# A change to a kernel

A Trainium2 kernel in raw Bass. Each change is traced through the code before it is run; then its result is given, and at the end why.

## The inputs

The reference program's inputs, by name, type and shape:

~~~text
L0_attn_hidden_state: float32 [8, 256, 128]
L0_attn_attention_mask: int32 [4, 256]
L0_attn_w_q: float32 [128, 128]
L0_attn_w_k: float32 [128, 128]
L0_attn_w_v: float32 [128, 128]
L0_attn_w_o: float32 [128, 128]
L0_ffn_ln1_g: float32 [128]
L0_ffn_ln1_b: float32 [128]
L0_ffn_attn_w: float32 [128, 128]
L0_ffn_ln2_g: float32 [128]
L0_ffn_ln2_b: float32 [128]
L0_ffn_gate_w: float32 [8, 128]
L0_ffn_gate_proj: float32 [8, 512, 128]
L0_ffn_up_proj: float32 [8, 512, 128]
L0_ffn_down_proj: float32 [8, 128, 512]
~~~

## The kernel

This version passes the check below. Parts that the changes do not touch are left out, as marked.

~~~python
from contextlib import ExitStack
import concourse.bass as bass
from concourse import mybir
P = 128
F32 = mybir.dt.float32
BF16 = mybir.dt.bfloat16
U32 = mybir.dt.uint32
I32 = mybir.dt.int32
ALU = mybir.AluOpType
ACT = mybir.ActivationFunctionType
AX = mybir.AxisListType
EPS = 1e-5
# ... lines 13 to 18 left out
EXPERTS = 8
# ... lines 20 to 22 left out
ROW = 132
C_IDENT, C_UPPER, C_ONES, C_IOTA, C_REGION, C_DEST = 0, 128, 256, 384, 400, 416
C_LOWER, C_STEP, C_TILE, C_PAD, C_SHARE, C_END = 424, 488, 504, 544, 676, 684
# ... lines 26 to 41 left out
def block_kernel(nc, x, wqk, wv, wo, attn_w, gate_w, norms, gate_up, down, consts, out):
    NB, S, D = x.shape
    QT = S // P
    NT = NB * QT
    TOKENS = NB * S
    INTER = down.shape[1] // EXPERTS
    IC = INTER // P
    REGION = TOKENS + P
    TILES = -(-(TOP * TOKENS + EXPERTS * (P - 1)) // P)
# ... lines 51 to 57 stand in the diff
    ys = nc.dram_tensor("routed_results", [TOP * TOKENS, D], F32, kind="Internal").ap()
    ctx = ExitStack()
    with ctx:
        def sb(name, shape, dt=F32):
            return ctx.enter_context(nc.sbuf_tensor(name, shape, dt))
        def bank(name):
            return ctx.enter_context(nc.psum_tensor(name, [P, 512], F32))
        def sem(name):
            return ctx.enter_context(nc.semaphore(name))
        cst = sb("cst", [P, C_END])
        ident = cst[:, C_IDENT:C_IDENT + P]
        iota8 = cst[:, C_IOTA:C_IOTA + 16].rearrange("p (t e) -> p t e", e=EXPERTS)
        region_base = cst[:, C_REGION:C_REGION + 16]
        ident_b = sb("ident_b", [P, P], BF16)
        upper_b = sb("upper_b", [P, P], BF16)
        ones_b = sb("ones_b", [P, P], BF16)
        neg_half = sb("neg_half", [P, NT])
        table_loaded = sb("table_loaded", [P, 1])
        neg_one = sb("neg_one", [P, QT])
        neg_mean = sb("neg_mean", [P, NT])
        neg_mean_y, neg_mean_z, neg_mean_h = sb("neg_mean_y", [P, QT]), sb("neg_mean_z", [P, QT]), sb("neg_mean_h", [P, QT])
        wqk_sb = sb("wqk_sb", [P, 2, P])
        wv_sb = sb("wv_sb", [P, P])
        wo_sb = sb("wo_sb", [P, P])
        attn_w_sb = sb("attn_w_sb", [P, P])
        gate_w_sb = sb("gate_w_sb", [P, EXPERTS])
        norms_sb = sb("norms_sb", [P, 4])
        x_sb = sb("x_sb", [P, NT, D])
        x2_sb = sb("x2_sb", [P, NT, D])
        h_sb = sb("h_sb", [P, NT, D])
# ... lines 88 to 92 left out
        xn = sb("xn", [P, QT, D])
        xnT = sb("xnT", [P, 2, S])
        parts = sb("parts", [P, 2, 2, PARTS, S], BF16)
        rest1 = sb("rest1", [P, 2, S])
        stacks = sb("stacks", [P, 2, 2, HEADS, S], BF16)
        q_stack, k_stack = stacks[:, 0], stacks[:, 1]
        neg_max = sb("neg_max", [P, 2, QT, HEADS])
        shift = sb("shift", [P, 2, QT, SHIFT_ROWS, HD], BF16)
        shiftT = sb("shiftT", [16, 2, S], BF16)
        v_aug = sb("v_aug", [P, 2, QT, HEADS, 32])
        probs = sb("probs", [P, 8, QT, S])
        u_sb = sb("u_sb", [P, 4, S])
# ... lines 105 to 111 stand in the diff
        y_r = sb("y_r", [P, QT])
        y_nb = sb("y_nb", [P, QT])
        yn = sb("yn", [P, QT, D])
        z_st = sb("z_st", [P, QT, 6])
        z_mv = sb("z_mv", [P, QT, 2])
        z_ve = sb("z_ve", [P, 2, QT])
        z_r = sb("z_r", [P, 2, QT])
        z_nb = sb("z_nb", [P, QT])
        z = sb("z", [P, QT, D])
        zn = sb("zn", [P, QT, D])
        znT = sb("znT", [P, S])
        h_st = sb("h_st", [P, QT, 6])
        h_mv = sb("h_mv", [P, QT, 2])
# ... lines 125 to 127 left out
        rows = sb("rows", [P, 2, QT, TOP, ROW])
        tT = sb("tT", [P, S])
# ... lines 130 to 135 left out
        before = sb("before", [P, 2, EXPERTS], BF16)
        gap = sb("gap", [P, QT])
        gap_e = sb("gap_e", [P, QT])
# ... lines 139 to 143 left out
        cnt = sb("cnt", [P, EXPERTS])
# ... lines 145 to 156 left out
        pad_at = sb("pad_at", [P, EXPERTS], I32)
        rows_in = sb("rows_in", [P, RING, ROW])
# ... lines 159 to 164 left out
        res = sb("res", [P, RING, D])
        room = stacks[:, :, :, :, :].rearrange("p w a h s -> p (w a h s)").bitcast(F32)
        ya = room[:, 0:TOP * NT * D].rearrange("p (c t d) -> p c t d", c=TOP, d=D)
        o1 = on = room[:, TOP * NT * D:(TOP + 1) * NT * D].rearrange("p (t d) -> p t d", d=D)
        o2 = x3 = room[:, (TOP + 1) * NT * D:(TOP + 2) * NT * D].rearrange("p (t d) -> p t d", d=D)
# ... lines 170 to 176 left out
        ps_max, ps_exp, ps_pv, ps_a, ps_c, ps_d = ps[0:2], ps[2:4], ps[4], ps[5], ps[6], ps[7]
        ps_gate, ps_up, ps_rT, ps_res = ps[0:2], ps[2:4], ps[4:6], ps[6:8]
        s_cst, s_wqk, s_wvo, s_wffn = sem("consts_in"), sem("wqk_in"), sem("small_weights_in"), sem("ffn_weights_in")
        s_xin = [sem("x_in_0"), sem("x_in_1"), sem("x_in_rest")]
        s_const_b, s_stack_ones, s_vzero, s_rows0 = sem("bf16_consts"), sem("stack_ones"), sem("v_ones"), sem("rows_cleared")
        s_xst, s_xmv, s_xve, s_xr = sem("x_stats"), sem("x_mean_var"), sem("x_var_eps"), sem("x_rstd")
        s_half = sem("exponents_ready")
        s_xnb, s_xnow, s_ynb, s_znb, s_hnb = sem("x_bias"), sem("x_scales_at_hand"), sem("y_bias"), sem("z_bias"), sem("h_bias")
        s_xn, s_xnT_ps, s_xnT = sem("x_normed"), sem("xT_in_psum"), sem("xT_in_sbuf")
        s_qk_ps, s_hi, s_rest, s_mid, s_lo = sem("qk_in_psum"), sem("high_part"), sem("rest_after_high"), sem("middle_part"), sem("low_part")
        s_parts = [sem("parts_in_dram_0"), sem("parts_in_dram_1")]
        s_stack = [[sem(f"stack_in_{p}{f}") for f in range(2)] for p in range(2)]
        s_v_ps, s_v = sem("v_in_psum"), sem("v_in_sbuf")
        s_smax_ps, s_smax = sem("max_scores_in_psum"), sem("max_found")
        s_sh_hi, s_sh, s_shT_ps, s_shT = sem("shift_high"), sem("shift_low"), sem("shiftT_in_psum"), sem("shiftT_in_sbuf")
        s_shin = [sem("shift_rows_in_0"), sem("shift_rows_in_1")]
# ... lines 193 to 199 stand in the diff
        s_hst, s_hmv, s_hve, s_hr, s_hn = sem("h_stats"), sem("h_mean_var"), sem("h_var_eps"), sem("h_rstd"), sem("h_normed")
        s_tT_ps, s_tT, s_lg_ps, s_lg = sem("tT_in_psum"), sem("tT_in_sbuf"), sem("logits_in_psum"), sem("logits_in_sbuf")
        s_top, s_idx, s_oh, s_chb, s_inb, s_bef = sem("top_values"), sem("top_indices"), sem("one_hots"), sem("chosen_bf16"), sem("batch_counted"), sem("counts_before")
        s_gap, s_gape, s_gaps, s_w0, s_w1 = sem("logit_gap"), sem("gap_exp"), sem("gap_sum"), sem("weight_0"), sem("weight_1")
        s_pl_ps, s_pl, s_slot = sem("places_in_psum"), sem("chosen_places_in_sbuf"), sem("slots_ready")
# ... lines 205 to 211 stand in the diff
        s_res_ps, s_aux, s_res = sem("result_in_psum"), sem("weight_and_destination"), sem("result_ready")
        s_ysc = [sem(f"results_scattered_{i}") for i in range(RING)]
        s_ya = [sem("results_in_0"), sem("results_in_1")]
        s_o1, s_o2, s_ost, s_omv, s_ove, s_or, s_on, s_x3 = (sem("h_plus_first"), sem("ffn_out"), sem("ffn_stats"), sem("ffn_mean_var"),
                                                            sem("ffn_var_eps"), sem("ffn_rstd"), sem("ffn_normed"), sem("x3_ready"))
        s_onb, s_out = sem("ffn_bias"), sem("out_written")
        block = ctx.enter_context(nc.Block())
# ... lines 219 to 223 left out
        def tile_at(b, t):
            return at(b.n * QT + t)
        def scattered(b):
            return SCATTER * (b.pair + 1) + 16 * b.parity
        def wait(eng, s, value, own=False):
            if not isinstance(value, int) or value > 0:
                eng.wait_ge(s, value)
                if own and not isinstance(value, int):
                    eng.nop(nofuse=True)
        def pipeline(eng, step):
# ... lines 234 to 236 left out
            with eng.Fori(0, (NB - 4) // 2) as i:
                step(Batch(i * 2 + 2, 0, i + 1), a=True, m=True, e=True, c=True, d=True)
                step(Batch(i * 2 + 3, 1, i + 1), a=True, m=True, e=True, c=True, d=True)
            step(fixed(NB - 2), a=False, m=True, e=True, c=True, d=True)
            step(fixed(NB - 1), a=False, m=False, e=True, c=True, d=True)
            step(fixed(NB), a=False, m=False, e=False, c=True, d=True)
            step(fixed(NB + 1), a=False, m=False, e=False, c=False, d=True)
        def max_turn(s, m, e, h):
# ... lines 245 to 250 stand in the diff
            with eng.Fori(1, TILES // RING - 1) as i:
                for slot in range(RING):
                    body(Tile(i * RING + slot, slot, i))
            for n in range(TILES - RING, TILES):
                body(fixed_tile(n), last=n == TILES - 1)
        def units(eng, body):
            with eng.Fori(0, NB // 4) as i:
                for slot in range(2):
                    body(Tile(i * 2 + slot, slot, i))
        def at(n, k=1):
            return slice(n, n + k) if isinstance(n, int) else bass.ds(n, k)
        @block.sync
        def _(sp):
            sp.dma_start(x_sb[:, 0:QT, :], x[0].rearrange("(t p) d -> p t d", p=P)).then_inc(s_xin[0], 16)
            sp.dma_start(cst[:, :], consts).then_inc(s_cst, 16)
            sp.dma_start(wqk_sb[:, :, :], wqk).then_inc(s_wqk, 16)
            sp.dma_start(x_sb[:, QT:2 * QT, :], x[1].rearrange("(t p) d -> p t d", p=P)).then_inc(s_xin[1], 16)
            sp.dma_start(wv_sb[:, :], wv).then_inc(s_wvo, 16)
            sp.dma_start(wo_sb[:, :], wo).then_inc(s_wvo, 16)
            sp.dma_start(attn_w_sb[:, :], attn_w).then_inc(s_wvo, 16)
            sp.dma_start(gate_w_sb[:, :], gate_w).then_inc(s_wvo, 16)
            sp.dma_start(norms_sb[:, :], norms).then_inc(s_wvo, 16)
            sp.dma_start(x_sb[:, 2 * QT:NT, :], x[2:NB].rearrange("b (t p) d -> p (b t) d", p=P)).then_inc(s_xin[2], 16)
            def send_parts(b):
                wait(sp, s_lo, b.n + 1, own=True)
                for f in range(2):
                    sp.dma_start(parts_dram[b.parity, f].rearrange("w i c t -> c (w i) t"),
                                 parts[64 * f:64 * f + 64, b.parity].rearrange("c w i t -> c (w i) t")).then_inc(s_parts[f], 16)
            def stack(b, f, between=lambda: None):
                wait(sp, s_parts[f], 16 * (b.n + 1), own=True)
                wait(sp, s_sexp_ps, (b.n - 2) * HEADS + HD * f + HD, own=True)
                k_parts = parts_dram[b.parity, f, 1].rearrange("i (d s) t -> (i d) (s t)", s=HD)
                sp.dma_start(k_stack[0:STACK, b.parity, HD * f:HD * f + HD, :],
                             k_parts.unsqueeze(0).to_broadcast([PARTS, PARTS * HD, HD * S])).then_inc(s_stack[b.parity][f], 16)
                for i in range(PARTS):
# ... lines 286 to 288 left out
                    sp.dma_start(q_stack[24 * i:24 * i + 24, b.parity, HD * f:HD * f + HD, :],
                                 q_part.unsqueeze(0).to_broadcast([PARTS, HD, HD * S])).then_inc(s_stack[b.parity][f], 16)
            def shift_rows(b, f):
                wait(sp, s_shT, 2 * b.n + f + 1, own=True)
                sp.dma_start(q_stack[STACK:STACK + SHIFT_ROWS, b.parity, HD * f:HD * f + HD, :], shiftT[:, f, :]
                             ).then_inc(s_shin[f], 16)
            def step(s, a, m, e, c, d, first=False):
# ... lines 296 to 302 left out
                if e:
                    shift_rows(s, 1)
                    for w_sb, w in ((gate_up_sb, gate_up), (down_sb, down)):
                        share = w.shape[1] // NB
                        cols = slice(s.n * share, s.n * share + share) if isinstance(s.n, int) else bass.ds(s.n * share, share)
                        sp.dma_start(w_sb[:, cols], w[:, cols]).then_inc(s_wffn, 16)
                if a:
                    send_parts(s.plus(2))
                    stack(s.plus(2), 0, between=lambda: shift_rows(s.plus(1), 0))
                elif m:
                    shift_rows(s.plus(1), 0)
                if a:
# ... lines 315 to 327 stand in the diff
                wait(sp, s_aux, t.n - RING + 1, own=True)
                sp.dma_start(rows_in[:, t.slot, :], xs[bass.ds(row, P), :]).then_inc(s_rin[t.slot], 16)
            tiles(sp, load_rows)
            for s_ in s_ysc:
                sp.wait_ge(s_, TILES // RING * 16)
            ys_v = ys.rearrange("(c t p) d -> p c t d", c=TOP, p=P)
            out_v = out.rearrange("b (t p) d -> p (b t) d", p=P)
            def load(n):
                for c in range(TOP):
                    sp.dma_start(ya[:, c, n * UT:n * UT + UT, :], ys_v[:, c, n * UT:n * UT + UT, :]).then_inc(s_ya[n % 2], 16)
            def store(u):
                for k in range(2):
                    wait(sp, s_x3, 2 * u.n + k + 1, own=True)
                    tiles_ = at(u.n * UT + k * QT, QT)
                    sp.dma_start(out_v[:, tiles_, :], x3[:, tiles_, :]).then_inc(s_out, 16)
            for n in range(NB // 2):
                if n >= 2:
                    sp.wait_ge(s_onb, n - 1)
                load(n)
            units(sp, store)
            sp.wait_ge(s_out, 16 * NB)
        @block.tensor
        def _(pe):
# ... lines 351 to 363 left out
            def project_qk(b):
                wait(pe, s_xnT, b.n + 1)
                for w in range(2):
                    last = nc.tensor.matmul(ps_a[:, w * S:w * S + S], wqk_sb[:, w, :], xnT[:, b.parity, :], start=True, stop=True)
# ... lines 368 to 373 left out
            def max_scores(b, h):
# ... lines 375 to 377 left out
                for t in range(QT):
                    last = nc.tensor.matmul(ps_max[h % 2][:, t * S:t * S + S], q_stack[0:STACK, b.parity, h, t * P:t * P + P],
                                            k_stack[0:STACK, b.parity, h, :], start=True, stop=True)
                last.then_inc(s_smax_ps, 1)
            def exp_scores(b, h):
# ... lines 383 to 385 left out
                for t in range(QT):
                    last = nc.tensor.matmul(ps_exp[h % 2][:, t * S:t * S + S], k_stack[:, b.parity, h, t * P:t * P + P],
                                            q_stack[:, b.parity, h, :], start=True, stop=True)
                last.then_inc(s_sexp_ps, 1)
            def pv(b, g):
# ... lines 391 to 395 left out
                for t in range(QT):
                    for j in range(4):
                        h = 4 * g + j
                        last = nc.tensor.matmul(ps_pv[32 * j:32 * j + 32, (g % 2) * S:(g % 2) * S + S],
# ... lines 400 to 402 left out
            def ctx_tile(b, t):
                for g in range(4):
                    last = nc.tensor.transpose(ps_c[:, g * P:g * P + P], u_sb[:, g, t * P:t * P + P], ident)
                last.then_inc(s_uT, 1)
            def ctx_T(b):
                wait(pe, s_ctx, 2 * b.n + 2)
                for t in range(QT):
                    last = nc.tensor.transpose(ps_c[:, t * P:t * P + P], ctx_sb[:, t, :], ident)
                last.then_inc(s_ctxT_ps, 1)
# ... lines 412 to 435 left out
            def step(s, a, m, e, c, d, first=False):
                A, M, C, D_ = s.plus(2), s.plus(1), s.plus(-1), s.plus(-2)
# ... lines 438 to 442 left out
                    project_qk(A)
                for h in range(HEADS):
                    turn = max_turn(s, m, e, h)
                    if turn:
                        max_scores(*turn)
                    if e:
                        exp_scores(s, h)
# ... lines 450 to 456 stand in the diff
                        x_T(A, lambda: wait(pe, s_shT, 2 * s.n + 1))
                    if h == 3 and e:
                        shift_T(s, 1, (lambda: wait(pe, s_xnT, A.n + 1)) if a else (lambda: wait(pe, s_shT, 2 * s.n + 1)))
                    if h == 2 and d:
                        if not m:
                            wait(pe, s_pl, D_.n)
                        zn_T(D_)
                    if h == 4 and c:
                        wait(pe, s_ctx, 2 * C.n + 1)
                        ctx_tile(C, 1)
                    if h == 4 and d:
                        two_tiles(D_, ps_d, s_znT, D_.n + 1, znT, attn_w_sb[:, :], P, s_aw_ps)
# ... lines 469 to 473 left out
                    if h == 6 and c:
                        ctx_T(C)
                    if h == 8 and c:
                        two_tiles(C, ps_c, s_ctxT, C.n + 1, ctxT, wo_sb[:, :], P, s_y_ps)
# ... lines 478 to 481 left out
                    if h == 9 and d:
                        h_T(D_)
                    if h == 11 and m:
                        shift_T(M, 0, lambda: wait(pe, s_v, M.n + 1))
                    if h == 11 and d:
                        two_tiles(D_, ps_d, s_tT, D_.n + 1, tT, gate_w_sb[:, :], EXPERTS, s_lg_ps)
                    if h == 13 and e:
                        pv(s, 2)
                    if h == 15 and d:
                        wait(pe, s_lg, D_.n + 1)
                        places(D_)
# ... lines 493 to 499 left out
            nc.tensor.matmul(ps_c[:, 0:EXPERTS], ones_b[:, :], before[:, NB % 2, :], start=True, stop=True).then_inc(s_cnt_ps, 1)
            pe.wait_ge(s_tab, TABLE_STEPS)
# ... lines 502 to 518 left out
            def down_product(t):
                p = t.parity
                col = pe.value_load(table[0:1, 2, at(t.n)], min_val=0, max_val=(EXPERTS - 1) * INTER)
                wait(pe, s_hid, t.n + 1)
                wait(pe, s_res, t.n - 1)
                for k in range(IC):
                    last = nc.tensor.matmul(ps_res[p][:, 0:P], hidT[:, p, k * P:k * P + P],
                                            down_sb[:, bass.ds(col + k * P, P)], start=(k == 0), stop=(k == IC - 1))
# ... lines 527 to 539 left out
        def _(act):
            def x_T(b):
                wait(act, s_xnT_ps, b.n + 1)
                nc.scalar.copy(xnT[:, b.parity, :], ps_a[:, 0:S]).then_inc(s_xnT, 1)
            def high_part(b):
                wait(act, s_qk_ps, b.n + 1)
                nc.scalar.copy(parts[:, b.parity, :, 0, :], ps_a[:, :].rearrange("p (w t) -> p w t", w=2)).then_inc(s_hi, 1)
            def middle_part(b):
                wait(act, s_rest, b.n + 1)
                nc.scalar.copy(parts[:, b.parity, :, 1, :], rest1[:, :, :]).then_inc(s_mid, 1)
            def normed(src, dst, r, nb, done):
                for t in range(QT):
                    nc.scalar.activation(dst(t), src(t), ACT.Identity, bias=nb(t), scale=r(t)).then_inc(done, 1)
            def x_normed(b):
                wait(act, s_xnow, b.n + 1)
                wait(act, s_xnT_ps, b.n)
                now = x_now[:, b.parity]
                normed(lambda t: x_sb[:, tile_at(b, t), :], lambda t: xn[:, t, :],
# ... lines 558 to 565 stand in the diff
                       lambda t: z_r[:, 0, t:t + 1], lambda t: z_nb[:, t:t + 1], s_z)
            def h_normed(b):
                wait(act, s_hnb, b.n + 1)
                normed(lambda t: h_sb[:, tile_at(b, t), :], lambda t: rows[:, b.parity, t, 0, 0:P],
                       lambda t: h_r[:, t:t + 1], lambda t: h_nb[:, t:t + 1], s_hn)
            def v_out(b):
                wait(act, s_v_ps, b.n + 1)
                nc.scalar.copy(v_aug[:, b.parity, :, :, 0:HD],
                               ps_a[:, 0:QT * P].rearrange("p (t h d) -> p t h d", t=QT, d=HD)).then_inc(s_v, 1)
            def exps(b, h):
# ... lines 576 to 578 left out
                act.wait_ge(s_sexp_ps, b.n * HEADS + h + 1)
                nc.scalar.activation(probs[:, h % 8, :, :].rearrange("p t s -> p (t s)"), ps_exp[h % 2][:, :], ACT.Exp,
                                     scale=SCALE).then_inc(s_exp, 1)
            def pv_out(b, k):
                wait(act, s_pv, b.n * 4 + 2 * k + 2)
                if k == 0:
                    wait(act, s_uT, 2 * b.n)
                nc.scalar.copy(u_sb[:, 2 * k:2 * k + 2, :].rearrange("p g s -> p (g s)"), ps_pv[:, :]).then_inc(s_u, 1)
# ... lines 587 to 595 stand in the diff
                                     scale=norms_sb[:, k:k + 1]).then_inc(done, 1)
            def gap_exp(b):
                wait(act, s_gap, b.n + 1)
                nc.scalar.activation(gap_e[:, :], gap[:, :], ACT.Exp).then_inc(s_gape, 1)
            def step(s, a, m, e, c, d, first=False):
                A, M, C, D_ = s.plus(2), s.plus(1), s.plus(-1), s.plus(-2)
                if first:
                    x_normed(M)
# ... lines 604 to 612 left out
                for h in range(HEADS):
# ... lines 614 to 617 left out
                    if h == 1 and c:
                        pv_out(C, 1)
                    if h == 2 and a and e:
                        x_T(A)
                    if h == 2 and d:
                        affine(D_, s_znT_ps, znT[:, :], s_znT, 0)
                    if h == 3 and d:
                        z_of(D_)
                    if h == 5 and a and e:
                        high_part(A)
                    if h == 6 and c:
                        ctx_T(C)
                    if h == 7 and a and e:
# ... lines 631 to 638 stand in the diff
                        affine(D_, s_tT_ps, tT[:, :], s_tT, 2)
                    if h == 10 and e:
                        pv_out(s, 0)
                    if h == 11 and c:
                        y_normed(C)
                    if h == 14 and d:
                        gap_exp(D_)
# ... lines 646 to 651 stand in the diff
                nc.scalar.activation(rT[:, t.parity, :], ps_rT[t.parity][:, 0:P], ACT.Identity, bias=norms_sb[:, 3:4],
                                     scale=norms_sb[:, 2:3]).then_inc(s_rT, 1)
            def silu_of(t, first=False, last=False):
                if first:
                    row_T(t)
                if not last:
                    row_T(t.plus(1))
                wait(act, s_gate, t.n + 1)
                wait(act, s_hid, t.n - 1)
                nc.scalar.activation(silu[:, t.parity, :], ps_gate[t.parity][:, :], ACT.Silu).then_inc(s_silu, 1)
            tiles(act, silu_of)
            def normed_o(u):
                wait(act, s_onb, u.n + 1)
                for t in range(UT):
                    nc.scalar.activation(on[:, at(u.n * UT + t), :], o2[:, at(u.n * UT + t), :], ACT.Identity,
                                         bias=o_nb[:, u.slot, t:t + 1], scale=o_r[:, u.slot, t:t + 1]).then_inc(s_on, 1)
# ... lines 668 to 676 stand in the diff
            def x_stats(first, last):
                for t in range(first, last):
                    nc.vector.bn_stats(x_st[:, t, :], x_sb[:, t, :]).then_inc(s_xst, 1)
                dve.wait_ge(s_xst, last)
                for t in range(first, last):
                    nc.vector.bn_aggr(x_mv[:, t, :], x_st[:, t, :]).then_inc(s_xmv, 1)
            def x_scales(b):
                dve.wait_ge(s_xnb, min(b.n + 1, 3) if isinstance(b.n, int) else 3)
                nc.vector.tensor_copy(x_now[:, b.parity], x_rn[:, :, tiles_of(b)]).then_inc(s_xnow, 1)
            def zn_of(b):
                wait(dve, s_zr, b.n + 1)
                for t in range(QT):
                    nc.vector.tensor_scalar(zn[:, t, :], x2_sb[:, tile_at(b, t), :], z_mv[:, t, 0:1], z_r[:, 1, t:t + 1],
# ... lines 690 to 713 left out
            def ctx_tile(b, t):
                wait(dve, s_uT, 2 * b.n + t + 1)
                u = ps_c[:, :].rearrange("p (h r) -> p h r", r=32)
                nc.vector.reciprocal(den_r[:, t, :], u[:, :, HD:HD + 1].rearrange("p h r -> p (h r)")).then_inc(s_den, 1)
                wait(dve, s_den, 2 * b.n + t + 1)
                nc.vector.tensor_tensor(ctx_sb[:, t, :].rearrange("p (h d) -> p h d", d=HD), u[:, :, 0:HD],
                                        den_r[:, t, :].unsqueeze(2).to_broadcast([P, HEADS, HD]), ALU.mult).then_inc(s_ctx, 1)
            def h_out(b):
# ... lines 722 to 728 stand in the diff
            def top_two(b):
                wait(dve, s_lg, b.n + 1, own=True)
                for t in range(QT):
                    nc.vector.max(top8[:, t, :], logits[:, t, :]).then_inc(s_top, 1)
                wait(dve, s_top, 2 * b.n + 2, own=True)
                for t in range(QT):
                    nc.vector.max_index(idx8[:, t, :], top8[:, t, :], logits[:, t, :]).then_inc(s_idx, 1)
# ... lines 736 to 741 left out
            def both_choices(b):
                wait(dve, s_oh, b.n + 1)
                nc.vector.tensor_tensor(chosen_b[:, b.parity], chosen[:, 0], chosen[:, 1], ALU.add).then_inc(s_chb, 1)
            def slots_and_counts(b):
# ... lines 746 to 749 left out
                nc.vector.tensor_tensor(in_batch[:, :], chosen_b[:, b.parity, 0, :], chosen_b[:, b.parity, 1, :], ALU.add).then_inc(s_inb, 1)
                wait(dve, s_pl, b.n + 1)
                with nc.allow_low_precision(reason="the sum is a whole number below 2 ** 24"):
                    nc.vector.tensor_reduce(slot[:, b.parity, :], place_c[:, :, :].rearrange("p c (t e) -> p (c t) e", e=EXPERTS),
                                            AX.X, ALU.add).then_inc(s_slot, 1)
                wait(dve, s_inb, b.n + 1)
                nc.vector.tensor_tensor(before[:, 1 - b.parity, :], before[:, b.parity, :], in_batch[:, :], ALU.add).then_inc(s_bef, 1)
            def step(s, a, m, e, c, d, first=False):
                A, M, C, D_ = s.plus(2), s.plus(1), s.plus(-1), s.plus(-2)
# ... lines 759 to 763 left out
                for h in range(HEADS):
# ... lines 765 to 773 left out
                    if h == 0 and d:
                        zn_of(D_)
                    if h == 3 and e:
                        shift_out(s, 1)
                    if h == 2 and c:
                        ctx_tile(C, 0)
                    if h == 4 and c:
                        ctx_tile(C, 1)
# ... lines 782 to 796 stand in the diff
                        logits_out(D_)
                    if h == 11 and m:
                        shift_out(M, 0)
                    if h == 12 and d:
                        top_two(D_)
                    if h == 12 and d:
                        one_hots(D_)
                    if h == 13 and d:
# ... lines 805 to 811 stand in the diff
            nc.vector.tensor_copy(ident_b[:, :], ident).then_inc(s_const_b, 1)
            nc.vector.tensor_copy(upper_b[:, :], cst[:, C_UPPER:C_UPPER + P]).then_inc(s_const_b, 1)
            nc.vector.tensor_copy(ones_b[:, :], cst[:, C_ONES:C_ONES + P]).then_inc(s_const_b, 1)
            nc.vector.tensor_copy(before[:, 0, :], cst[:, C_SHARE:C_END]).then_inc(s_bef, 1)
            dve.wait_ge(s_bef, 1)
            for b in range(2):
                dve.wait_ge(s_xin[b], 16)
# ... lines 819 to 822 left out
                nc.vector.memset(stacks[:, 1, p].rearrange("p h s -> p (h s)").bitcast(F32), TWO_ONES).then_inc(s_stack_ones, 1)
            pipeline(dve, step)
            steps = [0]
            def link(instruction):
                steps[0] += 1
                instruction.then_inc(s_tab, 1)
                dve.wait_ge(s_tab, steps[0])
            def row_of(column, n):
# ... lines 831 to 836 stand in the diff
            link(nc.vector.tensor_reduce(n_tiles[:, :], tile_gt[:, :, :], AX.X, ALU.add))
            link(nc.vector.tensor_tensor(tile_lo[:, :, :], n_tiles[:, :].unsqueeze(1).to_broadcast([P, EXPERTS, EXPERTS]), tri, ALU.mult))
            link(nc.vector.tensor_reduce(tile_end[:, :], tile_lo[:, :, :], AX.X, ALU.add))
            link(nc.vector.tensor_tensor(past[:, :, :], row_of(C_TILE, TILES).unsqueeze(2).to_broadcast([P, TILES, EXPERTS]),
                                         tile_end[:, :].unsqueeze(1).to_broadcast([P, TILES, EXPERTS]), ALU.is_ge))
            link(nc.vector.tensor_tensor(past_n[:, :, :], past[:, :, :], n_tiles[:, :].unsqueeze(1).to_broadcast([P, TILES, EXPERTS]),
                                         ALU.mult))
            link(nc.vector.tensor_reduce(tile_e[:, :], past[:, :, :], AX.X, ALU.add))
            link(nc.vector.tensor_reduce(tile_s[:, :], past_n[:, :, :], AX.X, ALU.add))
            link(nc.vector.tensor_tensor(tile_row[:, 0, :], row_of(C_TILE, TILES), tile_s[:, :], ALU.subtract))
            link(nc.vector.tensor_scalar(tile_w[:, 1, :], tile_e[:, :], EXPERTS - 0.5, float(P), ALU.is_lt, ALU.mult))
            link(nc.vector.tensor_tensor(tile_row[:, 1, :], tile_row[:, 0, :], tile_w[:, 1, :], ALU.mult))
# ... lines 849 to 855 stand in the diff
                p = t.slot
                wait(dve, s_rin[p], t.round * 16 + 16)
                wait(dve, s_ysc[p], t.round * 16)
                nc.vector.tensor_copy(dest[:, p:p + 1], rows_in[:, p, P + 1:P + 2])
                nc.vector.tensor_copy(weight[:, p:p + 1], rows_in[:, p, P:P + 1]).then_inc(s_aux, 1)
            def hidden(t):
                p = t.parity
# ... lines 863 to 871 left out
            def place_weights(t):
                col = dve.value_load(table[0:1, 1, at(t.n)], min_val=0, max_val=(EXPERTS - 1) * 2 * INTER)
                wait(dve, s_up, t.n - 1)
                nc.vector.tensor_copy(w_now[:, t.parity, :], gate_up_sb[:, bass.ds(col, 2 * INTER)]).then_inc(s_wn, 1)
# ... lines 876 to 887 left out
            def add(u):
                n, p = u.n, u.slot
                dve.wait_ge(s_ya[p], u.round * 32 + 32)
                nc.vector.tensor_tensor(o1[:, unit(u), :], ya[:, 0, unit(u), :], h_sb[:, unit(u), :], ALU.add).then_inc(s_o1, 1)
                wait(dve, s_o1, n + 1)
                nc.vector.tensor_tensor(o2[:, unit(u), :], ya[:, 1, unit(u), :], o1[:, unit(u), :], ALU.add).then_inc(s_o2, 1)
                wait(dve, s_o2, n + 1, own=True)
                for t in range(UT):
                    nc.vector.bn_stats(o_st[:, p, t, :], o2[:, at(n * UT + t), :]).then_inc(s_ost, 1)
                wait(dve, s_ost, n * UT + UT, own=True)
                for t in range(UT):
                    nc.vector.bn_aggr(o_mv[:, p, t, :], o_st[:, p, t, :]).then_inc(s_omv, 1)
            units(dve, add)
        @block.gpsimd
        def _(pool):
            def rstd(b, mv, ve, nm, r, nb, s_mv, s_ve, s_r, s_nb):
                wait(pool, s_mv, 2 * b.n + 2, own=True)
                nc.gpsimd.tensor_scalar(ve[:, :], mv[:, :, 1], EPS, None, ALU.add).then_inc(s_ve, 1)
                nc.gpsimd.tensor_scalar(nm[:, :], mv[:, :, 0], -1.0, None, ALU.mult).then_inc(s_ve, 1)
                wait(pool, s_ve, 2 * b.n + 2, own=True)
                nc.gpsimd.tensor_tensor(r[:, :], ve[:, :], neg_half[:, 0:QT], ALU.pow).then_inc(s_r, 1)
                wait(pool, s_r, b.n + 1, own=True)
                nc.gpsimd.tensor_tensor(nb[:, :], nm[:, :], r[:, :], ALU.mult).then_inc(s_nb, 1)
            def low_part(b):
                wait(pool, s_mid, b.n + 1, own=True)
                nc.gpsimd.tensor_tensor(parts[:, b.parity, :, 2, :], rest1[:, :, :], parts[:, b.parity, :, 1, :],
                                        ALU.subtract).then_inc(s_lo, 1)
            def x_rstd(first, last, count):
                pool.wait_ge(s_xmv, last)
                nc.gpsimd.tensor_scalar(x_ve[:, first:last], x_mv[:, first:last, 1], EPS, None, ALU.add).then_inc(s_xve, 1)
                nc.gpsimd.tensor_scalar(neg_mean[:, first:last], x_mv[:, first:last, 0], -1.0, None, ALU.mult).then_inc(s_xve, 1)
                pool.wait_ge(s_xve, 2 * count)
                nc.gpsimd.tensor_tensor(x_rn[:, 0, first:last], x_ve[:, first:last], neg_half[:, 0:last - first], ALU.pow).then_inc(s_xr, 1)
# ... lines 921 to 923 left out
            def x2(b):
                wait(pool, s_yn, 2 * b.n + 2, own=True)
                nc.gpsimd.tensor_tensor(x2_sb[:, tiles_of(b), :], yn[:, :, :], x_sb[:, tiles_of(b), :], ALU.add).then_inc(s_x2, 1)
            def z_rstd(b):
                wait(pool, s_zmv, 2 * b.n + 2, own=True)
                nc.gpsimd.tensor_scalar(z_ve[:, 0, :], z_mv[:, :, 1], EPS, None, ALU.add).then_inc(s_zve, 1)
                nc.gpsimd.tensor_scalar(z_ve[:, 1, :], z_mv[:, :, 1], 1.0 + EPS, EPS * EPS, ALU.mult, ALU.add).then_inc(s_zve, 1)
                nc.gpsimd.tensor_scalar(neg_mean_z[:, :], z_mv[:, :, 0], -1.0, None, ALU.mult).then_inc(s_zve, 1)
                wait(pool, s_zve, 3 * b.n + 3, own=True)
                nc.gpsimd.tensor_tensor(z_r[:, :, :].rearrange("p a t -> p (a t)"), z_ve[:, :, :].rearrange("p a t -> p (a t)"),
                                        neg_half[:, 0:2 * QT], ALU.pow).then_inc(s_zr, 1)
                wait(pool, s_zr, b.n + 1, own=True)
                nc.gpsimd.tensor_tensor(z_nb[:, :], neg_mean_z[:, :], z_r[:, 0, :], ALU.mult).then_inc(s_znb, 1)
            def copy_rows(b):
                wait(pool, s_hn, 2 * b.n + 2, own=True)
                nc.gpsimd.tensor_scalar(rows[:, b.parity, :, 1, 0:P], rows[:, b.parity, :, 0, 0:P], 1.0, 0.0, ALU.mult, ALU.add).then_inc(s_hn2, 1)
                at = rows[:, b.parity, :, :, P + 1]
                nc.gpsimd.tensor_scalar(at, at, float(2 * S), None, ALU.add).then_inc(s_dst, 1)
            def weights(b):
                wait(pool, s_gape, b.n + 1, own=True)
                nc.gpsimd.tensor_scalar(gap_s[:, :], gap_e[:, :], 1.0, None, ALU.add).then_inc(s_gaps, 1)
                wait(pool, s_gaps, b.n + 1, own=True)
                nc.gpsimd.tensor_tensor(rows[:, b.parity, :, 0, P], gap_s[:, :], neg_one[:, :], ALU.pow).then_inc(s_w0, 1)
                wait(pool, s_w0, b.n + 1, own=True)
                nc.gpsimd.tensor_tensor(rows[:, b.parity, :, 1, P], gap_e[:, :], rows[:, b.parity, :, 0, P], ALU.mult).then_inc(s_w1, 1)
            def scatter(b):
                wait(pool, s_hn2, b.n + 1, own=True)
                wait(pool, s_dst, b.n + 1, own=True)
                wait(pool, s_w1, b.n + 1, own=True)
                wait(pool, s_slot, b.n + 1, own=True)
                for k in range(TOP):
                    for t in range(QT):
                        j = k * QT + t
                        nc.gpsimd.indirect_dma_start(
                            out=xs[:, :], out_offset=bass.IndirectOffsetOnAxis(ap=slot[:, b.parity, j:j + 1], axis=0),
                            in_=rows[:, b.parity, t, k, :], in_offset=None,
                            bounds_check=EXPERTS * REGION - 1, oob_is_err=False).then_inc(s_scat[b.parity], 16)
            def step(s, a, m, e, c, d, first=False):
                C, D_ = s.plus(-1), s.plus(-2)
                if first:
# ... lines 964 to 972 left out
                    nc.gpsimd.tensor_copy(rows[:, :, :, :, P + 1], cst[:, C_DEST:C_DEST + 8].rearrange("p (a t c) -> p a t c", a=2, t=QT)
                                          ).then_inc(s_rows0, 1)
                    pool.wait_ge(s_rows0, 2)
                    nc.gpsimd.dma_start(xs[EXPERTS * REGION:EXPERTS * REGION + P, :], cst[:, C_PAD:C_PAD + ROW]).then_inc(s_scat[1], 16)
                    x_rstd(2 * QT, NT, 3)
                if d:
                    prev = D_.plus(-2 if isinstance(D_.n, int) else -1)
                    if not isinstance(prev.n, int) or prev.n >= 0:
                        wait(pool, s_scat[prev.parity], scattered(prev), own=True)
                    rstd(D_, h_mv, h_ve, neg_mean_h, h_r, h_nb, s_hmv, s_hve, s_hr, s_hnb)
                if a and e:
                    low_part(s.plus(2))
                if d:
                    copy_rows(D_)
                if c:
                    rstd(C, y_mv, y_ve, neg_mean_y, y_r, y_nb, s_ymv, s_yve, s_yr, s_ynb)
                    x2(C)
                    z_rstd(C)
                if d:
                    weights(D_)
                    scatter(D_)
            nc.gpsimd.memset(neg_half[:, :], -0.5).then_inc(s_half, 1)
# ... lines 995 to 999 left out
            pool.wait_ge(s_tab, TABLE_STEPS)
            def scatter_results(t):
                p = t.slot
                wait(pool, s_res, t.n + 1, own=True)
                nc.gpsimd.indirect_dma_start(
                    out=ys[:, :], out_offset=bass.IndirectOffsetOnAxis(ap=dest[:, p:p + 1], axis=0),
# ... lines 1006 to 1013 left out
            def finish(u):
                n, p = u.n, u.slot
                wait(pool, s_omv, n * UT + UT, own=True)
                nc.gpsimd.tensor_scalar(o_ve[:, p, :], o_mv[:, p, :, 1], EPS, None, ALU.add).then_inc(s_ove, 1)
                nc.gpsimd.tensor_scalar(neg_mean_o[:, p, :], o_mv[:, p, :, 0], -1.0, None, ALU.mult).then_inc(s_ove, 1)
                wait(pool, s_ove, 2 * n + 2, own=True)
                nc.gpsimd.tensor_tensor(o_r[:, p, :], o_ve[:, p, :], neg_half[:, 0:UT], ALU.pow).then_inc(s_or, 1)
                wait(pool, s_or, n + 1, own=True)
                nc.gpsimd.tensor_tensor(o_nb[:, p, :], neg_mean_o[:, p, :], o_r[:, p, :], ALU.mult).then_inc(s_onb, 1)
                for k in range(2):
                    tiles_ = at(n * UT + k * QT, QT)
                    wait(pool, s_on, n * UT + k * QT + QT, own=True)
                    nc.gpsimd.tensor_tensor(x3[:, tiles_, :], on[:, tiles_, :], x2_sb[:, tiles_, :], ALU.add).then_inc(s_x3, 1)
            units(pool, finish)
def constants(np, tokens, batch, region):
# ... lines 1029 to 1040 left out
    c[:, C_TILE:C_TILE + C_PAD - C_TILE] = np.arange(C_PAD - C_TILE)
    c[:, C_SHARE:C_END] = np.arange(EXPERTS) * (region // P)
    c[:, C_PAD + P + 1] = TOP * tokens
# ... lines 1044 to 1076 left out
~~~

## The check

Each version is built for the chip and then run in the instruction-level simulator with its race detector on. The run must end, and the outputs must be finite and agree with the reference within bounds. A version can fail by a data race, a semaphore race, a deadlock, NaN or inf, wrong values, a read of memory that it has not written, or a refusal by the build. The simulator fills memory that was never written with NaN and refuses most reads of bytes that still belong to an earlier tile. The race detector takes semaphore waits and drains, with what follows from them, as order. Queue order serves between TensorE's matmuls and transposes, except in the row-tile case below; on another engine it does not order a compute instruction's write after an earlier compute instruction's read, whatever the distance. It also counts as data races, when nothing orders them, two engines on one PSUM bank and 32-partition quadrant, reads included; two matmuls from different row tiles of one tiling mode into one bank and quadrant; and two Pool instructions in which different Q7 cores both read or both write the same 16 partitions, the cores being counted from each operand's start partition. A wait on an engine's compute instruction covers its earlier compute instructions. Most reads of SBUF or PSUM bytes last written under another tensor's name are refused, padding included.

## Change 1, to the kernel above

~~~diff
--- before.py
+++ after.py
@@ -51,7 +51,7 @@
     TILES += -TILES % RING
     SCALE = 1.0 / float(D) ** 0.5
     SCATTER = TOP * QT * 16
-    TABLE_STEPS = 16
+    TABLE_STEPS = 15
     assert D == P and QT == 2 and HEADS * HD == D and (EXPERTS - 1) * (REGION // P) + NT <= 256
     xs = nc.dram_tensor("routed_rows", [EXPERTS * REGION + P, ROW], F32, kind="Internal").ap()
     parts_dram = nc.dram_tensor("qk_parts", [2, 2, 2, PARTS, P // 2, S], BF16, kind="Internal").ap()
@@ -105,7 +105,6 @@
         den_r = sb("den_r", [P, QT, HEADS])
         ctx_sb = sb("ctx_sb", [P, QT, D])
         ctxT = sb("ctxT", [P, S])
-        y_sb = sb("y_sb", [P, QT, D])
         y_st = sb("y_st", [P, QT, 6])
         y_mv = sb("y_mv", [P, QT, 2])
         y_ve = sb("y_ve", [P, QT])
@@ -193,7 +192,7 @@
         s_sexp_ps, s_exp, s_pv = sem("exp_scores_in_psum"), sem("probs_ready"), sem("pv_group_done")
         s_u = sem("pv_bank_copied")
         s_uT, s_den, s_ctx = sem("ctx_tile_in_psum"), sem("denominators_inverted"), sem("ctx_tile_ready")
-        s_ctxT_ps, s_ctxT, s_y_ps, s_y = sem("ctxT_in_psum"), sem("ctxT_in_sbuf"), sem("y_in_psum"), sem("y_in_sbuf")
+        s_ctxT_ps, s_ctxT, s_y_ps = sem("ctxT_in_psum"), sem("ctxT_in_sbuf"), sem("y_in_psum")
         s_yst, s_ymv, s_yve, s_yr, s_yn, s_x2 = sem("y_stats"), sem("y_mean_var"), sem("y_var_eps"), sem("y_rstd"), sem("y_normed"), sem("x2_ready")
         s_zst, s_zmv, s_zve, s_zr, s_z, s_zn = sem("x2_stats"), sem("x2_mean_var"), sem("x2_var_eps"), sem("x2_rstd"), sem("z_ready"), sem("z_normed")
         s_znT_ps, s_znT, s_aw_ps, s_h = sem("znT_in_psum"), sem("znT_in_sbuf"), sem("attn_w_in_psum"), sem("h_ready")
@@ -205,7 +204,7 @@
         s_hn2, s_dst = sem("rows_copied"), sem("destinations_written")
         s_scat = [sem("rows_scattered_0"), sem("rows_scattered_1")]
         s_cnt_ps, s_tab = sem("counts_in_psum"), sem("table_step")
-        s_pad = sem("padding_written")
+        s_pad_at, s_pad = sem("ends_of_filled_rows"), sem("padding_written")
         s_rin = [sem(f"rows_in_{i}") for i in range(RING)]
         s_wn, s_rT_ps, s_rT = sem("expert_weights_placed"), sem("rowsT_in_psum"), sem("rowsT_in_sbuf")
         s_gate, s_up, s_silu, s_hid = sem("gate_in_psum"), sem("up_in_psum"), sem("silu_ready"), sem("hidden_ready")
@@ -245,6 +244,11 @@
             if h < LAG:
                 return (s, HEADS - LAG + h) if e else None
             return (s.plus(1), h - LAG) if m else None
+        def write_padding(eng, experts):
+            eng.wait_ge(s_pad_at, 1)
+            for e in experts:
+                row = eng.value_load(pad_at[0:1, e:e + 1], min_val=0, max_val=EXPERTS * REGION - P)
+                eng.dma_start(xs[bass.ds(row, P), :], cst[:, C_PAD:C_PAD + ROW]).then_inc(s_pad, 16)
         def tiles(eng, body):
             for n in range(RING):
                 body(fixed_tile(n), first=n == 0)
@@ -315,13 +319,11 @@
                     stack(s.plus(2), 1)
             sp.wait_ge(s_stack_ones, 3)
             pipeline(sp, step)
-            sp.wait_ge(s_tab, TABLE_STEPS)
-            for e_ in range(EXPERTS):
-                row = sp.value_load(pad_at[0:1, e_:e_ + 1], min_val=0, max_val=EXPERTS * REGION - P)
-                sp.dma_start(xs[bass.ds(row, P), :], cst[:, C_PAD:C_PAD + ROW]).then_inc(s_pad, 16)
+            write_padding(sp, range(0, EXPERTS, 2))
             sp.wait_ge(s_pad, 16 * EXPERTS)
             for p in range(2):
                 sp.wait_ge(s_scat[p], scattered(fixed(NB - 2 + p)))
+            sp.wait_ge(s_tab, TABLE_STEPS)
             def load_rows(t, first=False, last=False):
                 row = sp.value_load(table[0:1, 0, at(t.n)], min_val=0, max_val=EXPERTS * REGION)
                 wait(sp, s_rT_ps, t.n - RING + 1, own=True)
@@ -450,7 +452,7 @@
                     if h == 0 and c:
                         pv(C, 3)
                     if h == 2 and c:
-                        wait(pe, s_y, C.n)
+                        wait(pe, s_yn, 2 * C.n)
                         wait(pe, s_u, 2 * C.n + 2)
                         ctx_tile(C, 0)
                     if h == 2 and a and e:
@@ -558,8 +560,7 @@
                        lambda t: now[:, 0, t:t + 1], lambda t: now[:, 1, t:t + 1], s_xn)
             def y_normed(b):
                 wait(act, s_ynb, b.n + 1)
-                wait(act, s_y, b.n + 1)
-                normed(lambda t: y_sb[:, t, :], lambda t: yn[:, t, :], lambda t: y_r[:, t:t + 1], lambda t: y_nb[:, t:t + 1], s_yn)
+                normed(lambda t: ps_c[:, t * P:t * P + P], lambda t: yn[:, t, :], lambda t: y_r[:, t:t + 1], lambda t: y_nb[:, t:t + 1], s_yn)
             def z_of(b):
                 wait(act, s_znb, b.n + 1)
                 normed(lambda t: x2_sb[:, tile_at(b, t), :], lambda t: z[:, t, :],
@@ -587,9 +588,6 @@
             def ctx_T(b):
                 wait(act, s_ctxT_ps, b.n + 1)
                 nc.scalar.copy(ctxT[:, :], ps_c[:, 0:S]).then_inc(s_ctxT, 1)
-            def y_out(b):
-                wait(act, s_y_ps, b.n + 1)
-                nc.scalar.copy(y_sb[:, :, :].rearrange("p t d -> p (t d)"), ps_c[:, 0:S]).then_inc(s_y, 1)
             def affine(b, ready, dst, done, k):
                 wait(act, ready, b.n + 1)
                 nc.scalar.activation(dst, ps_d[:, 0:S], ACT.Identity, bias=norms_sb[:, k + 1:k + 2],
@@ -631,8 +629,6 @@
                         middle_part(A)
                     if h == 7 and d:
                         h_normed(D_)
-                    if h == 8 and c:
-                        y_out(C)
                     if h == 9 and m:
                         v_out(M)
                     if h == 9 and d:
@@ -646,6 +642,8 @@
             act.wait_ge(s_half, 1)
             nc.scalar.activation(table_loaded[:, :], neg_half[:, 0:1], ACT.Exp)
             pipeline(act, step)
+            write_padding(act, range(1, EXPERTS, 2))
+            nc.scalar.activation(table_loaded[:, :], gap_e[:, 0:1], ACT.Silu)
             def row_T(t):
                 wait(act, s_rT_ps, t.n + 1)
                 wait(act, s_up, t.n - 1)
@@ -668,9 +666,10 @@
             units(act, normed_o)
         @block.vector
         def _(dve):
-            def stats(b, src, st, mv, s_st, s_mv):
+            def stats(src, st, s_st):
                 for t in range(QT):
                     nc.vector.bn_stats(st[:, t, :], src(t)).then_inc(s_st, 1)
+            def mean_var(b, st, mv, s_st, s_mv):
                 wait(dve, s_st, 2 * b.n + 2, own=True)
                 for t in range(QT):
                     nc.vector.bn_aggr(mv[:, t, :], st[:, t, :]).then_inc(s_mv, 1)
@@ -722,7 +721,6 @@
                 wait(dve, s_aw_ps, b.n + 1)
                 nc.vector.tensor_tensor(h_sb[:, tiles_of(b), :], ps_d[:, 0:S].rearrange("p (t d) -> p t d", t=QT), z[:, :, :],
                                         ALU.add).then_inc(s_h, 1)
-                wait(dve, s_h, b.n + 1, own=True)
             def logits_out(b):
                 wait(dve, s_lg_ps, b.n + 1)
                 nc.vector.tensor_copy(logits[:, :, :].rearrange("p t e -> p (t e)"), ps_d[:, 0:QT * EXPERTS]).then_inc(s_lg, 1)
@@ -782,15 +780,20 @@
                     if h == 4 and d:
                         wait(dve, s_z, 2 * D_.n + 2)
                         h_out(D_)
+                    if h == 4 and d:
+                        wait(dve, s_h, D_.n + 1, own=True)
+                        stats(lambda t: h_sb[:, tile_at(D_, t), :], h_st, s_hst)
                     if h == 5 and d:
-                        stats(D_, lambda t: h_sb[:, tile_at(D_, t), :], h_st, h_mv, s_hst, s_hmv)
+                        mean_var(D_, h_st, h_mv, s_hst, s_hmv)
                     if h == 6 and a and e:
                         rest_of(A)
                     if h == 9 and m:
                         shift_high(M, 0)
+                    if h == 8 and c:
+                        wait(dve, s_y_ps, C.n + 1, own=True)
+                        stats(lambda t: ps_c[:, t * P:t * P + P], y_st, s_yst)
                     if h == 9 and c:
-                        wait(dve, s_y, C.n + 1, own=True)
-                        stats(C, lambda t: y_sb[:, t, :], y_st, y_mv, s_yst, s_ymv)
+                        mean_var(C, y_st, y_mv, s_yst, s_ymv)
                     if h == 10 and m:
                         shift_low(M, 0)
                     if h == 11 and d:
@@ -805,7 +808,9 @@
                         both_choices(D_)
                     if h == 13 and c:
                         wait(dve, s_x2, C.n + 1, own=True)
-                        stats(C, lambda t: x2_sb[:, tile_at(C, t), :], z_st, z_mv, s_zst, s_zmv)
+                        stats(lambda t: x2_sb[:, tile_at(C, t), :], z_st, s_zst)
+                    if h == 14 and c:
+                        mean_var(C, z_st, z_mv, s_zst, s_zmv)
                     if h == 15 and d:
                         slots_and_counts(D_)
             dve.wait_ge(s_cst, 16)
@@ -831,6 +836,7 @@
                 return cst[:, column:column + n]
             tri = row_of(C_LOWER, EXPERTS * EXPERTS).rearrange("p (a b) -> p a b", b=EXPERTS)
             dve.wait_ge(s_cnt_ps, 1)
+            nc.vector.tensor_copy(pad_at[:, :], ps_c[:, 0:EXPERTS]).then_inc(s_pad_at, 1)
             link(nc.vector.tensor_tensor(cnt[:, :], ps_c[:, 0:EXPERTS], region_base[:, 0:EXPERTS], ALU.subtract))
             link(nc.vector.tensor_tensor(tile_gt[:, :, :], cnt[:, :].unsqueeze(2).to_broadcast([P, EXPERTS, 16]),
                                          row_of(C_STEP, 16).unsqueeze(1).to_broadcast([P, EXPERTS, 16]), ALU.is_gt))
@@ -849,7 +855,6 @@
             link(nc.vector.scalar_tensor_tensor(table[:, 0, :], tile_e[:, :], float(REGION), tile_row[:, 1, :], ALU.mult, ALU.add))
             link(nc.vector.tensor_scalar(table[:, 1, :], tile_e[:, :], float(EXPERTS - 1), float(2 * INTER), ALU.min, ALU.mult))
             link(nc.vector.tensor_scalar(table[:, 2, :], tile_e[:, :], float(EXPERTS - 1), float(INTER), ALU.min, ALU.mult))
-            link(nc.vector.tensor_tensor(pad_at[:, :], cnt[:, :], region_base[:, 0:EXPERTS], ALU.add))
             assert steps[0] == TABLE_STEPS
             dve.wait_ge(s_wffn, 32 * NB)
             def aux(t):
~~~

### Trace

1. Hunks in order.
   - TABLE_STEPS goes from 16 to 15.
   - y_sb goes.
   - Semaphore s_y goes, and s_pad_at comes.
   - write_padding(eng, experts) is new. It reads pad_at and cst, writes xs and increments s_pad.
   - SP pads experts 0, 2, 4, 6 and moves its s_tab wait after the s_scat waits.
   - PE's ctx_tile(C, 0) waits s_yn at 2*C.n in place of s_y at C.n.
   - ACT's y_normed reads ps_c; y_out and its call go.
   - ACT pads experts 1, 3, 5, 7, then runs a Silu from gap_e into table_loaded.
   - DVE's stats splits into stats and mean_var. The y statistics read ps_c at h == 8, the wait on s_h moves, and the z aggregation moves to h == 14.
   - DVE writes pad_at straight from ps_c, and the last link goes.

2. Table count. One `link(` is removed and none added; the pad_at copy is not a link. The passing assert had 16, so `assert steps[0] == TABLE_STEPS` meets 15. PE and Pool wait for 15 through the same constant. SP reads table only in load_rows, behind its moved `sp.wait_ge(s_tab, TABLE_STEPS)`. This holds.

3. pad_at value. `before` starts from C_SHARE, e*(REGION//P) on each partition. The ones matmul sums 128 partitions to e*REGION plus the count. The old form subtracted region_base and added it back, so the integer is the same. The largest is 7*REGION + TOKENS = 8*REGION - P, exactly max_val. The copy is fp32 PSUM to int32 SBUF on VectorE, with a PSUM read and a 4-byte SBUF write, which is legal.

4. Padding semaphores. Can the s_pad wait be met by a partial set? Four DMAs from SP and four from ACT give 8*16 = 128, and `sp.wait_ge(s_pad, 16 * EXPERTS)` asks for all 128. Both queues may issue HWDGE copies. s_pad_at has one increment, and both waits ask for 1. cst is covered too: DVE passed `dve.wait_ge(s_cst, 16)` before that increment. Each pad covers 128 rows from the end of its own region's filled rows, so the two queues touch disjoint rows. The old padding also did not wait for scatters, and those fill rows below each end; no overlap arises.

5. Bank ps_c, batch C = 0. PE's two_tiles writes ps_c at h == 8 and raises s_y_ps. DVE waits `s_y_ps, C.n + 1` = 1 and issues two bn_stats; mean_var waits s_yst = 2 at h == 9. Pool's rstd waits s_ymv = 2 and raises s_ynb. ACT's y_normed waits s_ynb = 1, then reads ps_c. Do ACT and DVE read the bank together? No: s_ynb follows s_ymv, which follows the wait on s_yst. y_normed's own removed wait on s_y is replaced through this chain.

6. The next PE write is ctx_tile for C = 1, behind `wait(pe, s_yn, 2 * C.n)` = 2, which is both normed tiles of batch 0. In a middle step C = 5 it waits for 10. For the last batch C = NB-1, the count matmul into ps_c follows places(NB-1), whose logits come through h, z and x2 from y_normed(NB-1). The bank is free by then.

7. Deadlock around the earlier DVE wait at h == 8. PE at h == 8 needs s_ctxT from ACT at h == 6, and score banks released by earlier turns. The exact score waits are in left-out lines. The new s_yn wait at h == 2 needs ACT's h == 11 of the previous step. That needs Pool's rstd(C) after low_part and copy_rows, fed by ACT's h == 7 and DVE's h == 9 of that previous step. Nothing in that chain asks for the later PE work. No cycle appears.

8. Moved statistics. h_out's final wait on s_h now stands immediately before `stats(lambda t: h_sb...`; the write is ordered before the read. bn_aggr for h still waits s_hst = 2*b.n + 2. The z bn_aggr is at h == 14 with a wait on s_zst, and Pool's z_rstd waits on s_zmv. Reuse of y_st is covered by the s_x2 wait at h == 13, reached through Pool after s_ymv. Reuse of z_st and h_st is covered through s_zr at h == 0, since Pool waited on s_zmv and on the earlier s_hmv.

9. The new ACT instruction `nc.scalar.activation(table_loaded[:, :], gap_e[:, 0:1], ACT.Silu)`. Who wrote gap_e last? gap_exp(NB-1), on ACT itself, in step NB+1 at h == 14: `nc.scalar.activation(gap_e[:, :], gap[:, :], ACT.Exp).then_inc(s_gape, 1)`. With c, m, e false in that step, no printed ACT compute follows it. ACT then goes to write_padding and the Silu. Is there a wait between them that covers the Exp? ACT never waits on s_gape in the printed lines; Pool's weights does, for its own use.

10. Could s_pad_at carry the order? It comes from DVE after s_cnt_ps, which is PE's count matmul after `before` is complete. DVE's last batch chain runs top_two, one_hots, both_choices, s_pl, s_inb, s_bef. It uses logits, places and chosen values, not gap_e, the weights or the last scatter. The SP padding does not wait for weights either, and ACT does not wait for SP. Lines 746-749 and 493-499 are left out, but no printed dependency needs gap_exp(NB-1) there. The value_loads and DMA issues on ACT are not completion waits on the Exp.

11. Does queue order serve? ScalarE's queue is strict FIFO in issue, but the Trainium skill, on VectorE's DRAIN, records a ScalarE accumulator output read stale by the next op when no semaphore stands between them. The check counts only waits and drains as order outside TensorE. The Exp's write of gap_e column 0 and the Silu's read of it are an unordered write and read. The value does not matter to any output, since table_loaded is not used, but the access counts.

12. table_loaded itself: its first write by the opening Exp is followed by many ACT instructions that other engines await before s_pad_at, so the second write is ordered. gap_e is read by Pool's weights at the same time as the Silu, two SBUF reads, which is harmless.

13. Weighing. The PSUM move, padding split and counts close. The only access left open is the Silu's read of gap_e after ACT's own Exp in the last step. The forecast is a data race reported on gap_e, unless a wait in the left-out lines carries s_gape into the chain that ends at s_pad_at.

Verdict before the run: it fails with a data race (chance of passing: 36 in 100).

### Result

The version failed with a data race.

~~~text
RaceCondition: Single-core race (core 0)
READ(gap_e) without proper synchronization with prior op WRITE(gap_e) which is Activation instruction #273, but this READ is only synchronized with Activation instructions through #272.
Prior Instruction I-3267 : ACT Activation wait:S[logit_gap]>=8 out=[dt.float32@gap_e_set:[[2, 128], [1, 2]]] in=[dt.float32@gap_set:[[2, 128], [1, 2]], 0, 1, 0] func=ActivationFunctionType.Exp  update:S[gap_exp]++1
Current Instruction I-3325 : ACT Activation out=[dt.float32@table_loaded_set:[[1, 128], [1, 1]]] in=[dt.float32@gap_e_set:[[2, 128], [1, 1]], 0, 1, 0] func=ActivationFunctionType.Silu 
~~~

## Trying a fix

Step 9 found this fault. The READ of gap_e is I-3325, the Silu into table_loaded; the WRITE is I-3267, ACT's Exp, instruction #273, with order only through #272. Its wait, logit_gap >= 8, marks the last batch. The repair needs ACT to await s_gape at NB.

~~~diff
--- before.py
+++ after.py
@@ -644,4 +644,5 @@
             pipeline(act, step)
             write_padding(act, range(1, EXPERTS, 2))
+            act.wait_ge(s_gape, NB)
             nc.scalar.activation(table_loaded[:, :], gap_e[:, 0:1], ACT.Silu)
             def row_T(t):
~~~

gap_exp raises s_gape once for each of the NB batches, so a wait for NB counts every increment, the last Exp's included, and it also covers the opening write of table_loaded. The Exp stands earlier on ACT and needs nothing from the padding, so the wait cannot deadlock. No buffer or other count moves. The remaining risk is a second fault hidden in the padding or the routed part, which steps 2 to 4 found closed; it weighs little. Chance of passing: 89 in 100.

The patched version passed the check.

The run confirms that the wait for `s_gape` at NB closes the read of gap_e, and it shows no second fault; the patched version was not run on a chip. It cures the fault with the one order that the read needs, and gives up no part of the change. The forecast says of the routed part, "which steps 2 to 4 found closed", but those steps treat the table count, pad_at and the padding, not the routed products. No other printed place needs the same mend.

## Why change 1 failed

The deciding rule comes from the check's description: outside TensorE, waits and drains make order, and queue order does not serve for a write and a later read. Before the change the printed reads of `gap_e` stood in Pool's `weights`, behind `wait(pool, s_gape, b.n + 1, own=True)`; the added Silu has no such wait.

On a chip the Trainium skill warns that a ScalarE accumulator output used as the next op's scale is read stale without a semaphore. Here a stale value would land only in `table_loaded`, which no printed line reads, so no output would suffer. Not run on a chip.

The trace in hindsight. The forecast before the first run was right. Steps 9 and 10 decided it, and they hold: the Silu's operand was traced to `gap_exp(NB-1)`, and the printed path into `s_pad_at` was shown to miss `s_gape`.

Recounts hold: 15 links, 8*16 = 128 for `s_pad`, 7*REGION + TOKENS = 8*REGION - P, and `s_yn` at 2 and 10 for C = 1 and 5.

Step 7 left the exact score waits to left-out lines, and step 10 named lines it could not see. The message settles step 10's doubt. The patched version keeps the direct `ps_c` reads, the split padding and the moved statistics, and its pass bears out steps 2 to 8 for this check, taken together.

To carry over. When an instruction is added, be it only a dummy activation that loads a table early, check who last wrote its input, the same engine included unless it is TensorE, and find the wait or drain that orders that write before the read. An unused result does not exempt the read from the race check.
